# A change to a kernel

A Trainium2 kernel in raw Bass. Each change is traced through the code before it is run; then its result is given, and at the end why.

## The inputs

From the reference program:

~~~python
kernel_name = 'mk_flamingo_gated_d4_seqx_r4_6bbbd5'
~~~

The reference program's inputs, by name, type and shape:

~~~text
x: float32 [8, 256, 256]
ctx_1024: float32 [8, 77, 256]
mask_BxSxS2_bf1: bool [8, 256, 77]
g_xattn: float32 [4]
g_ffn: float32 [4]
L0_xattn_Wq: float32 [256, 256]
L0_xattn_bq: float32 [256]
L0_xattn_Wk: float32 [256, 256]
L0_xattn_bk: float32 [256]
L0_xattn_Wv: float32 [256, 256]
L0_xattn_bv: float32 [256]
L0_xattn_Wo: float32 [256, 256]
L0_xattn_bo: float32 [256]
L0_ffn_router_w: float32 [256, 8]
L0_ffn_router_b: float32 [8]
L0_ffn_sw1: float32 [256, 512]
L0_ffn_sb1: float32 [512]
L0_ffn_sw2: float32 [512, 256]
L0_ffn_sb2: float32 [256]
L0_ffn_rw1: float32 [8, 256, 512]
L0_ffn_rb1: float32 [8, 512]
L0_ffn_rw2: float32 [8, 512, 256]
L0_ffn_rb2: float32 [8, 256]
L1_xattn_Wq: float32 [256, 1024]
L1_xattn_Wkv: float32 [256, 2048]
L1_xattn_Wo: float32 [1024, 256]
L1_xattn_null_kv: float32 [2, 64]
L1_xattn_q_scale: float32 [64]
L1_xattn_k_scale: float32 [64]
L1_xattn_ln_in_g: float32 [256]
L1_xattn_ln_in_b: float32 [256]
L1_xattn_ln_ctx_g: float32 [256]
L1_xattn_ln_ctx_b: float32 [256]
L1_xattn_ln_out_g: float32 [256]
L1_xattn_ln_out_b: float32 [256]
L1_ffn_Wr: float32 [256, 8]
L1_ffn_br: float32 [8]
L1_ffn_W1: float32 [8, 256, 1024]
L1_ffn_b1: float32 [8, 1024]
L1_ffn_W2: float32 [8, 1024, 256]
L1_ffn_b2: float32 [8, 256]
L2_xattn_Wq: float32 [256, 1024]
L2_xattn_bq: float32 [1024]
L2_xattn_Wk: float32 [256, 1024]
L2_xattn_bk: float32 [1024]
L2_xattn_Wv: float32 [256, 1024]
L2_xattn_bv: float32 [1024]
L2_xattn_Wo: float32 [1024, 256]
L2_xattn_bo: float32 [256]
L2_ffn_gate_W: float32 [8, 256]
L2_ffn_gate_b: float32 [8]
L2_ffn_wi_W: float32 [1024, 256]
L2_ffn_wi_b: float32 [1024]
L2_ffn_wo_W: float32 [256, 1024]
L2_ffn_wo_b: float32 [256]
L2_ffn_lora_A: float32 [8, 4, 256]
L2_ffn_lora_B: float32 [8, 1024, 4]
L3_xattn_Wq: float32 [256, 256]
L3_xattn_bq: float32 [256]
L3_xattn_Wk: float32 [256, 256]
L3_xattn_bk: float32 [256]
L3_xattn_Wv: float32 [256, 256]
L3_xattn_bv: float32 [256]
L3_xattn_Wo: float32 [256, 256]
L3_xattn_bo: float32 [256]
L3_ffn_gate_w: float32 [8, 256]
L3_ffn_gate_bias: float32 [8]
L3_ffn_w1: float32 [8, 256, 256]
L3_ffn_w3: float32 [8, 256, 256]
L3_ffn_w2: float32 [8, 256, 256]
L3_ffn_sw1: float32 [512, 256]
L3_ffn_sw3: float32 [512, 256]
L3_ffn_sw2: float32 [256, 512]
~~~

## The kernel

This version passes the check below. Parts that the changes do not touch are left out, as marked.

~~~python
from contextlib import ExitStack
import concourse.bass as bass
import numpy as np
from concourse import mybir
F32 = mybir.dt.float32
F32R = mybir.dt.float32r
U8 = mybir.dt.uint8
I32 = mybir.dt.int32
ACT = mybir.ActivationFunctionType
ALU = mybir.AluOpType
AX = mybir.AxisListType
P = 128
NBATCH = 8
SEQ = 256
D = 256
DC = D // P
TOKENS = NBATCH * SEQ
TILES = TOKENS // P
TPB = SEQ // P
CTX = 77
# ... lines 21 to 25 left out
UNIT = 512
CHUNK = 512
CHUNKS = TOKENS // CHUNK
BLOCK = 256
BLOCKS = (2 * TOKENS + 8 * (BLOCK - 1)) // BLOCK
# ... lines 31 to 35 left out
ATTN = [
    dict(name="a0", hd=16, keys=CTX, scale=0.25, rope=False, l2norm=False, mask=None),
    dict(name="a1", hd=64, keys=CTX + 1, scale=8.0, rope=False, l2norm=True, mask=None),
    dict(name="a2", hd=64, keys=CTX, scale=0.125, rope=False, l2norm=False, mask="given"),
    dict(name="a3", hd=16, keys=CTX, scale=0.25, rope=True, l2norm=False, mask="window"),
]
FFN = [
    dict(name="f0", routed=True, shared=1, units=9, per_expert=1, experts=8, bias_rows=9, lora=0, act="gelu"),
    dict(name="f1", routed=True, shared=0, units=16, per_expert=2, experts=8, bias_rows=8, lora=0, act="relu"),
    dict(name="f2", units=2, per_expert=2, experts=8, bias_rows=1, lora=4, act="relu"),
    dict(name="f3", routed=True, shared=2, units=10, per_expert=1, experts=8, bias_rows=0, lora=0, act="silu"),
# ... lines 47 to 57 left out
class Step:
    def __init__(self, engine, sem, per=0, base=0):
        self.engine, self.t = engine, Tally(sem, per, base)
    def round(self, i):
        self.t.round(i)
    def did(self, ins):
        self.t.add(ins)
    def then(self, ins):
        self.t.add(ins)
        self.engine.wait_ge(self.t.sem, self.t.value())
# ... lines 68 to 71 left out
def build(nc, dram, out, stages):
    with ExitStack() as whole:
# ... lines 74 to 81 left out
        def resident(name, shape, dt=F32):
            return whole.enter_context(nc.sbuf_tensor(name, shape, dt))
# ... lines 84 to 89 left out
        ctxT = resident("ctx_features", [P, DC, NBATCH * CTX])
        g_all = resident("g_all", [P, 8])
        tg = resident("tg", [P, 8])
        rank = resident("ranks", [P, TILES, 8])
        stats = resident("stats", [P, TILES, 6])
        mv = resident("mv", [P, TILES, 2])
        var = resident("var", [P, TILES])
# ... lines 97 to 103 stand in the diff
        homes.update(rows_room(nc, stages))
# ... lines 105 to 114 stand in the diff
        attentions, expert_layers = stages[0::2], stages[1::2]
        assert all(kind == "a" for kind, n in attentions) and all(kind == "f" for kind, n in expert_layers)
        for (_, a), (_, f), following in zip(attentions, expert_layers, [n for kind, n in attentions[1:]] + [None]):
            with ExitStack() as pair:
# ... lines 119 to 137 left out
    for kind, n in stages:
# ... lines 139 to 160 left out
        for rows in takes:
# ... lines 162 to 165 left out
def rows_room(nc, stages):
    homes = {}
    for kind, n in stages:
        cfg = (ATTN if kind == "a" else FFN)[n]
        with ExitStack() as room:
            homes[cfg["name"], "xT"] = room.enter_context(nc.sbuf_tensor(f"{cfg['name']}_xT_home", [P, DC, TOKENS], F32))
    return homes
def query_weights(env, n):
    inner, w = HEADS * ATTN[n]["hd"], env["context_w"]
    names = ["wq"] + (["wqr"] if ATTN[n]["rope"] else [])
    first = 3 if ATTN[n]["hd"] == 16 else 1
    return {k: w[:, (first + j) * DC * inner:(first + j + 1) * DC * inner].rearrange("p (c i) -> p c i", c=DC)
            for j, k in enumerate(names)}
def rows_part(env, n, sb, xn, depth, bank, stated):
# ... lines 180 to 182 left out
    name, own = cfg["name"], cfg["l2norm"]
    xT = env["homes"][name, "xT"]
    banks, places = depth
    sems = {k: env["sem"](f"{name}r_{k}") for k in (
        "loaded", "chain", "var_done", "rstd_done", "once", "stats2", "x_normed", "x_turned", "x_out")}
    ln_in = sb("ln_in", [P, 2, DC]) if own else None
    def load(sp):
        if own:
            sp.dma_start(ln_in[:], dram[f"{name}_ln_in"]).then_inc(sems["loaded"], 16)
    def load_late(sp):
# ... lines 193 to 195 left out
        step = Step(dve, sems["chain"], base=k)
# ... lines 197 to 201 left out
    def power(pool, k, tiles):
# ... lines 203 to 258 left out
    return dict(load=load, load_late=load_late, variance=variance, power=power, normalise=normalise,
                normalise_once=normalise_once, variance_again=variance_again, normalise_again=normalise_again,
                turn=turn, turned_out=turned_out)
# ... lines 262 to 271 left out
def context_part(env, n, sb, work, weights_loaded, rows):
# ... lines 273 to 278 left out
    own, rope = cfg["l2norm"], cfg["rope"]
    HALF = NBATCH // 2 * CTX
# ... lines 281 to 284 left out
    early, loads, null, late = [], [], [], []
    if own:
# ... lines 287 to 300 left out
        source = ctxnT
    else:
# ... lines 303 to 305 left out
        source = env["ctxT"]
# ... lines 307 to 320 left out
    sems = {k: env["sem"](f"{name}c_{k}") for k in (
        "early_in", "loaded", "null_in", "weights_in", "late_in", "chain", "cleared", "k_ready", "k_out", "v_ready", "v_out",
        "shaped", "bias_scaled", "cstats", "cvar_done", "crstd_done", "ctxn_done", "ctx_turned", "ctx_out", "squares",
        "squared", "inverted", "k_normed", "kn_turned", "kn_out")}
# ... lines 325 to 334 left out
    def load_early(sp):
        for dst, src in early:
            sp.dma_start(dst, src).then_inc(sems["early_in"], 16)
    def load(sp):
        rows["load"](sp)
        for dst, src in weight_loads:
# ... lines 341 to 350 stand in the diff
            sp.dma_start(dst, src).then_inc(sems["late_in"], 16)
        for k, moved in (("early_in", early), ("weights_in", weight_loads), ("loaded", loads), ("null_in", null), ("late_in", late)):
            if moved:
                sp.wait_ge(sems[k], 16 * len(moved))
    def normalise_start(dve):
# ... lines 356 to 475 left out
    def keys_out(act):
# ... lines 477 to 480 left out
        for j, (w, c, half) in enumerate(k_list):
# ... lines 482 to 490 left out
            elif hd == 16:
                dst, bias = (kT, bk) if w is wk else (kr, bkr)
# ... lines 493 to 518 left out
                act.wait_ge(sems["null_in"], 16 * len(null))
# ... lines 520 to 546 left out
    def values_out(dve, j):
# ... lines 548 to 553 left out
        if hd == 16:
            for odd in range(2):
                pairs = lambda v: v.rearrange("p (h o d) -> p h o d", o=2, d=hd)[:, :, odd, :]
# ... lines 557 to 565 left out
        step = Step(dve, sems["chain"])
# ... lines 567 to 573 left out
        step = Step(dve, sems["chain"])
# ... lines 575 to 588 left out
        step = Step(dve, sems["chain"])
# ... lines 590 to 610 left out
    def vector(dve):
# ... lines 612 to 615 left out
        if hd == 16:
            rows["variance"](dve, 0, slice(0, TILES))
            for b in range(NBATCH):
                rows["normalise"](dve, 0, b)
# ... lines 620 to 626 stand in the diff
                clear_values=clear_values,
                between=hd == 64 and not own, value_parts=len(v_list), rows=rows)
def emit_statistics(nc, dve, source, into, stats_done, var_done, rows=P, tiles=TILES, ready=False):
# ... lines 630 to 640 left out
def front_part(env, pair, n):
# ... lines 642 to 648 left out
    def sb(nm, shape, dt=F32):
        return pair.enter_context(nc.sbuf_tensor(f"{name}_{nm}", shape, dt))
# ... lines 651 to 658 left out
    else:
# ... lines 660 to 662 left out
        HC = UNIT // P
# ... lines 664 to 675 left out
    if routed and cfg["shared"]:
        HC = UNIT // P // (2 if cfg["act"] == "silu" else 1)
# ... lines 678 to 685 left out
    sems = {k: env["sem"](f"{name}f_{k}") for k in (
        "loaded", "stored", "chain", "var_done", "rstd_done", "normed", "row_gated", "row_added", "turned", "staged",
        "routed", "logits_out")}
    step = {}
    def tiles(b):
        return slice(b * TPB, (b + 1) * TPB)
    def load(sp):
        for dst, src in loads:
# ... lines 694 to 698 left out
                sems["stored"], 16)
        sp.wait_ge(sems["loaded"], 16 * len(loads))
        if routed:
            sp.wait_ge(sems["stored"], 16 * NBATCH)
    def variance(dve, b):
        chain = step.setdefault("chain", Step(dve, sems["chain"]))
# ... lines 705 to 711 left out
    def power(pool, b):
# ... lines 713 to 767 left out
    f.update(load=load, store=store, variance=variance, power=power, normalise=normalise, turn=turn,
             turned_out=turned_out, route=route, logits_out=logits_out, turned_left=sems["staged"],
             logits_left=sems["logits_out"], gate_row=gate_row if row is not None else None, add_row=add_row)
    return f
def ffn_layer(env, scope, n, following, front):
    cfg = FFN[n]
    nc = env["nc"]
    def sb(name, shape, dt=F32):
        return scope.enter_context(nc.sbuf_tensor(f"{cfg['name']}_{name}", shape, dt))
    routed = cfg.get("routed", False)
    t = dict(front=front, last=following is None)
# ... lines 779 to 785 stand in the diff
        t["xh"], t["xl"] = (env["homes"][cfg["name"], k] for k in ("xh", "xl"))
        t["uh"] = sb("uh", [32, TOKENS], F32R)
        t["ul"] = sb("ul", [32, TOKENS], F32R)
# ... lines 789 to 794 left out
        rows = rows_part(env, following, tables, *t["rows_places"](ATTN[following]), t["stated"])
    ahead = t["ahead"] = None if following is None else context_part(env, following, tables, t["work"], False, rows)
    with nc.Block() as block:
        @block.sync
        def _(sp):
            r_sync(sp)
# ... lines 801 to 808 stand in the diff
            e_gpsimd(pool)
            if ahead:
                t["operands_left"](pool)
# ... lines 812 to 832 left out
class Choice:
    def __init__(self, env, n, sb, sems, logits):
        nc, E = env["nc"], FFN[n]["experts"]
        self.nc, self.sems, self.logits, self.rank = nc, sems, logits, env["rank"]
# ... lines 837 to 844 left out
            self.sems["shifted"], 1)
    def exponentials(self, act):
        act.wait_ge(self.sems["shifted"], 1)
        self.nc.scalar.activation(self.b[:], self.a[:], ACT.Exp).then_inc(self.sems["exped"], 1)
# ... lines 849 to 851 left out
        dve.wait_ge(self.sems["exped"], 1)
# ... lines 853 to 865 left out
def find_rows(env, scope, n, t):
    cfg = FFN[n]
    nc, dram, psum, tg = env["nc"], env["dram"], env["psum"], env["tg"]
    before, ones, counting, marks, codes = (env[k] for k in ("before", "ones", "counting", "marks", "codes"))
    name, E = cfg["name"], cfg["experts"]
    gate = tg[:, 4 + n:5 + n]
    gates, logits, rb = t["gates"], t["front"]["logits"], t["front"]["rb"]
# ... lines 873 to 880 stand in the diff
    thresholds, up_to = sb("thresholds", [P, E, 8]), sb("up_to", [P, E, E])
    block_index = sb("block_index", [P, BLOCKS, E])
# ... lines 883 to 886 left out
    expert_f, rows_f = sb("expert_f", [P, BLOCKS]), sb("rows_f", [P, 2, TILES])
    consts = [(thresholds[:], dram["thresholds"]), (up_to[:], dram["up_to"]), (block_index[:], dram["block_index"])]
    low_row = sb("low_row", [P, 2 * TILES])
    reached, sums = sb("reached", [P, 2 * TILES]), sb("sums", [P, MARKS])
# ... lines 891 to 898 stand in the diff
    def choose_two(dve, step):
        if n in (0, 3):
            choose.softmax_rows(dve, step, c)
# ... lines 902 to 909 left out
        nc.vector.tensor_tensor(oh1[:], oh1[:], oh2[:], ALU.add).then_inc(sems["chosen"], 1)
        dve.wait_ge(sems["chosen"], 1)
# ... lines 912 to 914 left out
            dve.wait_ge(sems["exped"], 1)
# ... lines 916 to 923 left out
    def place_rows(dve, step):
        pairs, wide = [P, TILES, E], [P, E, E]
        dve.wait_ge(sems["counted"], 1)
# ... lines 927 to 934 left out
        dve.wait_ge(sems["consts"], 16 * len(consts))
# ... lines 936 to 946 left out
        first = totals
        step.then(nc.vector.tensor_tensor(first[:], oh1[:], oh2[:], ALU.subtract))
# ... lines 949 to 955 stand in the diff
        nc.vector.tensor_scalar(t["block_expert"][:], expert_f[:], float(E - 1), None, ALU.min).then_inc(
            sems["blocks_done"], 1)
        t["beside"](dve, "rows")
        return first, have
    def invert_rows(dve, step):
        wide = [P, 2 * TILES, MARKS]
        rows = rows_f[:].rearrange("p k t -> p (k t)")
# ... lines 963 to 966 left out
        nc.vector.tensor_tensor(at_least[:], at_least[:], codes[:].unsqueeze(2).to_broadcast(wide), ALU.mult).then_inc(
            sems["coded"], 1)
        t["beside"](dve, "reached")
        dve.wait_ge(sems["chain"], step.t.value())
        for q in range(4):
# ... lines 972 to 974 left out
            nc.vector.tensor_tensor(same_row[:, some, :], low_row[:, some].unsqueeze(2).to_broadcast([P, 8, P]),
                                    counting[:, 0:P].unsqueeze(1).to_broadcast([P, 8, P]), ALU.is_equal).then_inc(
                                        sems["same"], 1)
        t["beside"](dve, "same")
    def decode_rows(dve, step):
# ... lines 980 to 988 stand in the diff
        first, spare = place_rows(dve, step)
        invert_rows(dve, step)
        for k, choice in enumerate((first, oh2)):
# ... lines 992 to 996 left out
    def count_chosen(pe):
        pe.wait_ge(sems["chosen"], 1)
# ... lines 999 to 1001 left out
                         stop=True).then_inc(sems["counted"], 1)
    def sum_codes(pe):
        pe.wait_ge(sems["coded"], 1)
        for j in range(2 * TILES):
            if j % 8 == 0:
                pe.wait_ge(sems["same"], j // 8 + 1)
            last = nc.tensor.matmul(psum[:, 7, 0:MARKS], same_row[:, j, :], at_least[:, j, :], start=(j == 0),
                                    stop=(j == 2 * TILES - 1))
        last.then_inc(sems["summed"], 1)
    t.update(count_chosen=count_chosen, sum_codes=sum_codes)
    return sync, vector
def choose_low_rank(env, scope, n, t):
# ... lines 1014 to 1016 left out
    def sb(nm, shape, dt=F32):
        return scope.enter_context(nc.sbuf_tensor(f"{name}_{nm}_sb", shape, dt))
    sems = {k: env["sem"](f"{name}_{k}") for k in ("chain", "shifted", "exped", "masked")}
    choose = Choice(env, n, sb, sems, t["front"]["logits"])
    um = t["um"] = sb("um", [P, TILES, 32])
    t.update(exponentials=choose.exponentials, masked=sems["masked"])
# ... lines 1023 to 1025 left out
        step = Step(dve, sems["chain"])
# ... lines 1027 to 1033 left out
def experts(env, scope, n, t):
# ... lines 1035 to 1037 left out
    HC = UNIT // P
    xT, xh, xl, uh, ul = front["xT"], t["xh"], t["xl"], t["uh"], t["ul"]
    gate = env["tg"][:, 4 + n:5 + n]
    def sb(nm, shape, dt=F32):
        return scope.enter_context(nc.sbuf_tensor(f"{name}_{nm}_sb", shape, dt))
# ... lines 1043 to 1053 left out
    sems = {k: env["sem"](f"{name}x_{k}") for k in (
        "bias_in", "lora_in", "x_high", "x_low", "w1_high", "w1_low", "w2_high", "w2_low", "lora_high", "lora_low",
        "u_turned", "u_high", "u_low", "hidden", "product", "activated", "lowered", "added", "stated")}
# ... lines 1057 to 1077 left out
    def tensor(pe):
# ... lines 1079 to 1086 left out
        def first(u, c):
# ... lines 1088 to 1158 left out
    def vector(dve):
# ... lines 1160 to 1171 left out
        def first(u, c):
# ... lines 1173 to 1203 left out
    def operands_left(engine):
        engine.wait_ge(sems["product"], 4 * U * CHUNKS + PROD0)
    def banks_left(pe):
        pe.wait_ge(sems["activated"], HC * U * CHUNKS + HC)
        pe.wait_ge(sems["added"], 4 * U * CHUNKS + ADD0)
    def stated(dve, tiles):
        dve.wait_ge(sems["stated"], tiles)
# ... lines 1211 to 1217 stand in the diff
        act.sem_inc(sems["activated"], HC)
    def vector_credits(dve):
        dve.sem_inc(sems["lowered"], LOW0)
        dve.sem_inc(sems["added"], ADD0)
    return sync, gpsimd, tensor, scalar, vector, (tensor_credits, scalar_credits, vector_credits)
# ... lines 1223 to 1229 stand in the diff
    HC = HB // 2 if silu else HB
    func = {"gelu": ACT.Gelu, "relu": ACT.Relu, "silu": ACT.Silu}[cfg["act"]]
# ... lines 1232 to 1235 left out
    SUMS_AT = FIRST - 1 if shared == 1 else 5
    COMBINED = (1, 7) if shared == 1 else (4, 12, 20)
    gate, zero = env["tg"][:, 4 + n:5 + n], env["zero"][:]
    BT = BLOCK // P
# ... lines 1240 to 1246 stand in the diff
        return scope.enter_context(nc.sbuf_tensor(f"{name}_{nm}_sb", shape, dt))
    w1 = [sb(f"w1_{k}", [P, DC, UNIT]) for k in range(DEPTH * per_expert)]
    w2 = [sb(f"w2_{k}", [P, HC, D]) for k in range(DEPTH * per_expert)]
# ... lines 1250 to 1257 left out
    block_T = [sb(f"block_T{s}", [P, DC, BLOCK]) for s in range(2)]
    block_h = [sb(f"block_h{s}", [P, DC, BLOCK], F32R) for s in range(2)]
    block_l = [sb(f"block_l{s}", [P, DC, BLOCK], F32R) for s in range(2)]
# ... lines 1261 to 1267 stand in the diff
        free = [w1[2][:].rearrange("p c i -> p (c i)"), w1[3][:].rearrange("p c i -> p (c i)"),
                w2[1][:].rearrange("p h d -> p (h d)"), w2[2][:].rearrange("p h d -> p (h d)")]
        return (lambda tile: free[tile // 4][:, tile % 4 * D:(tile % 4 + 1) * D]), (1, None), lambda b: psum[:, 7, :]
    def stated(dve, tiles):
        dve.wait_ge(sems["stated"], tiles)
    def batch_tiles(b):
        return slice(b * TPB, (b + 1) * TPB)
    flat = t["xn_all"][:].rearrange("p t d -> p (t d)")
    t["work"].update({k: flat[:, j * 1024:(j + 1) * 1024] for j, k in enumerate(("ktm0", "ktm1", "kn0", "kn1"))})
    if DEPTH == 4 and not silu:
        for k, v in (("ktm2", w2[0]), ("kn2", w2[3]), ("square", hidden[0])):
            t["work"][k] = v[:].rearrange("p h d -> p (h d)")
    sems = {k: env["sem"](f"{name}x_{k}") for k in (
# ... lines 1281 to 1287 stand in the diff
    U0, R0 = len(HEAD) * shared, len(HEAD)
    hid_ps = lambda k: psum[:, 2 * k:2 * k + 2, :].rearrange("p b (m s) -> p (b m) s", s=BLOCK)
    y_ps = [psum[:, 4 + q, 0:D] for q in range(BT)]
    turn_ps = lambda s: psum[:, 6 + s, :].rearrange("p (c s) -> p c s", c=DC)
    def run(engine, body):
        rounds = (BLOCKS - max(DEPTH, 3)) // DEPTH
        for b in range(DEPTH):
            body(b, 0, b, max(DEPTH, 3))
        with engine.Fori(1, rounds) as i:
            for s in range(DEPTH):
                body(i * DEPTH + s, i, s, max(DEPTH, 3))
        for b in range(DEPTH * rounds, BLOCKS):
            body(b, b // DEPTH, b % DEPTH, BLOCKS - 1 - b)
    def begins(b):
        return isinstance(b, int) and b == 0
# ... lines 1303 to 1309 left out
    def earlier(b, i, s):
        return (b - 1, i, s - 1) if s else (b - 1, i - 1, DEPTH - 1)
    def uses(i, s):
# ... lines 1313 to 1319 stand in the diff
            engine.wait_ge(sems[f"row_in{s}"], i * 16 + 16)
            last = nc.vector.tensor_tensor(result[s % 2][:], psum[:, 4:4 + BT, 0:D],
                                           b2_row[s][:].unsqueeze(1).to_broadcast([P, BT, D]), ALU.add)
        last.then_inc(sems["result_out"], 1)
    def sync(sp):
# ... lines 1325 to 1331 stand in the diff
            for u, unit in enumerate(units):
                k = s * per_expert + u
                if freed:
                    sp.wait_ge(sems["w2_low"], (b - DEPTH) * per_expert + (u + 1))
                sp.dma_start(w1[k][:], dram[f"{name}_w1"][unit]).then_inc(sems[f"w_in{k}"], 16)
                sp.dma_start(w2[k][:], dram[f"{name}_w2"][unit]).then_inc(sems[f"w_in{k}"], 16)
            return expert, units
        def biases(what, s):
            expert, units = what
            if b2_row:
                sp.dma_start(b2_row[s][:], dram[f"{name}_b2"][bass.ds(expert, 1), :].to_broadcast([P, D])).then_inc(
                    sems[f"row_in{s}"], 16)
            for u, unit in enumerate(units if not silu else []):
                k = s * per_expert + u
                sp.dma_start(b1[k][:], dram[f"{name}_b1"][:, bass.ds(unit, 1), :]).then_inc(sems[f"b_in{k}"], 16)
        sp.wait_ge(t["blocks_done"], 1)
        for b in range(DEPTH):
            biases(weights(b, b, False), b)
        sp.wait_ge(sems["turned"], 1)
        if t["ahead"]:
# ... lines 1352 to 1363 stand in the diff
            if shared:
                sp.wait_ge(sems["result_out"], R0 + BLOCKS + max(0, b + 1 - len(HEAD)) + RESULT0)
            sp.dma_start(env["out"][b].rearrange("(h p) d -> p h d", p=P), x[:, batch_tiles(b), :]).then_inc(
                sems["output_stored"], 16)
        sp.wait_ge(sems["output_stored"], 16 * NBATCH)
    t["store_output"] = store_output
    def gpsimd(pool):
# ... lines 1371 to 1377 stand in the diff
                column = t["token_of"][:, b * BT + h:b * BT + h + 1]
# ... lines 1379 to 1397 stand in the diff
            pe.wait_ge(sems["hidden_out"], v * OUT - OUT + HIDDEN0)
            for m in range(HB):
# ... lines 1400 to 1403 left out
        def result_products(r, terms, begin, end):
            if begin:
                pe.wait_ge(sems["result_out"], r + RESULT0)
# ... lines 1407 to 1420 left out
        def first(b, i, s, u):
# ... lines 1422 to 1450 left out
        def body(b, i, s, ahead):
            for u in range(per_expert):
                if u + 1 < per_expert:
                    first(b, i, s, u + 1)
                elif ahead:
                    first(b + 1, *later(i, s, 1), 0)
                if u == per_expert - 1 and ahead >= 2:
                    turn(b + 2, *later(i, s, 2))
                second(b, i, s, u)
# ... lines 1460 to 1471 left out
    def scalar(act):
# ... lines 1473 to 1494 left out
        def body(b, i, s, ahead):
            for u in range(per_expert):
                k, v = s * per_expert + u, b * per_expert + u
                if not silu:
                    act.wait_ge(sems[f"b_in{k}"], i * 16 + 16)
                activate(v + U0, k % 2, None if silu else b1[k])
                if u == 0 and not begins(b) and ahead >= 1:
                    take(b + 1, (s + 1) % 2)
                if silu:
                    round_hidden(v + U0, k % 2)
                if follows(ahead, u, 2):
                    round_, k2 = unit_later(i, s, u, 2)
                    act.wait_ge(sems[f"w_in{k2}"], round_ * PER_UNIT + PER_UNIT)
                    act.wait_ge(hid_ready, (v + U0) * HB + (HB + READY0))
                    nc.scalar.activation(w1h[k % 2][:], w1[k2][:], ACT.Copy).then_inc(sems["w1_high"], 1)
                if u == 0 and RESULT_ON_ACT and not begins(b):
                    take_result(act, *earlier(b, i, s))
                if W2_HIGH_ON_ACT and not (begins(b) and u == 0) and follows(ahead, u, 1):
                    round_, k1 = unit_later(i, s, u, 1)
                    act.wait_ge(sems["multiplied"], v + (U0 + MULTIPLIED0))
                    nc.scalar.activation(w2h[(k + 1) % 2][:], w2[k1][:], ACT.Copy).then_inc(sems["w2_high"], 1)
# ... lines 1516 to 1539 left out
                                       ALU.mult, ALU.add).then_inc(sems["result_out"], 1)
# ... lines 1541 to 1564 left out
    def vector(dve):
# ... lines 1566 to 1574 left out
        def body(b, i, s, ahead):
            for u in range(per_expert):
                v, q = b * per_expert + u, (s * per_expert + u) % 2
                if silu:
                    gated(dve, v + U0, q)
                    if not begins(b) and ahead >= 1:
                        split_block(b + 1, (s + 1) % 2)
                    dve.wait_ge(sems["rounded"], v + 1)
                else:
                    dve.wait_ge(sems["hidden_out"], v * OUT + (U0 * OUT + OUT + HIDDEN0))
                    nc.vector.tensor_copy(hidden_h[q][:], hidden[q][:]).then_inc(sems["rounded"], 1)
                    dve.wait_ge(sems["rounded"], v + 1)
                low(hidden_l[q], hidden[q], hidden_h[q], "lowered")
                if u == 0 and not silu and not begins(b) and ahead >= 1:
                    split_block(b + 1, (s + 1) % 2)
                if follows(ahead, u, 2):
                    dve.wait_ge(sems["w1_high"], v + 3)
                    low(w1l[q], w1[unit_later(i, s, u, 2)[1]], w1h[q], "w1_low")
                if u == 0 and not RESULT_ON_ACT and not begins(b):
                    take_result(dve, *earlier(b, i, s))
                if follows(ahead, u, 1):
                    raw = w2[unit_later(i, s, u, 1)[1]]
                    if not W2_HIGH_ON_ACT and not (begins(b) and u == 0):
                        round_, k1 = unit_later(i, s, u, 1)
                        dve.wait_ge(sems[f"w_in{k1}"], round_ * PER_UNIT + PER_UNIT)
                        dve.wait_ge(sems["multiplied"], v + (U0 + MULTIPLIED0))
                        nc.vector.tensor_copy(w2h[1 - q][:], raw[:]).then_inc(sems["w2_high"], 1)
                    dve.wait_ge(sems["w2_high"], v + 2)
# ... lines 1603 to 1614 stand in the diff
            gated(dve, 6, 0)
            shared_result(dve, 2, 4)
# ... lines 1617 to 1634 left out
            dve.wait_ge(sems["result_out"], R0 + BLOCKS + RESULT0)
        combined = 0
        for k, b in enumerate(TAIL):
            shared_block(b, U0 + BLOCKS * per_expert + k * shared)
            if k:
                dve.wait_ge(sems["result_out"], R0 + BLOCKS + k + 1 + RESULT0)
# ... lines 1641 to 1643 left out
            combined = until
        ahead = t["ahead"] if t["ahead"] and t["ahead"]["between"] else None
# ... lines 1646 to 1650 left out
                ahead["rows"]["variance"](dve, j // 4 - 1, batch_tiles(j // 4 - 1))
            if ahead and j >= 8 and j % 4 == 0:
                ahead["rows"]["normalise"](dve, j // 4 - 2, j // 4 - 2)
        if not t["last"]:
            dve.wait_ge(sems["combined"], 2 * TILES)
            nc.vector.bn_stats(env["stats"][:, TILES - 1, :], x[:, TILES - 1, :]).then_inc(sems["stated"], 1)
        if ahead:
            ahead["rows"]["variance"](dve, NBATCH - 1, batch_tiles(NBATCH - 1))
# ... lines 1659 to 1661 left out
    def operands_left(engine):
        engine.wait_ge(sems["multiplied"], UNITS + MULTIPLIED0)
    def banks_left(pe):
# ... lines 1665 to 1671 stand in the diff
    def scalar_credits(act):
        act.sem_inc(sems["hidden_out"], HIDDEN0)
        act.sem_inc(sems["turned_out"], 2)
    def vector_credits(dve):
        dve.sem_inc(sems["result_out"], RESULT0)
        dve.sem_inc(sems["block_low"], 2)
    return sync, gpsimd, tensor, scalar, vector, (tensor_credits, scalar_credits, vector_credits)
def attention_layer(env, scope, n, front):
# ... lines 1680 to 1685 left out
    def sb(nm, shape, dt=F32):
        return scope.enter_context(nc.sbuf_tensor(f"{name}_{nm}_sb", shape, dt))
# ... lines 1688 to 1695 left out
def first_rows_and_keys(env, scope, n):
# ... lines 1697 to 1699 left out
    def sb(name_, shape, dt=F32):
        return scope.enter_context(nc.sbuf_tensor(f"{name}_{name_}", shape, dt))
    sems = {k: env["sem"](f"{name}s_{k}") for k in ("stated", "tables_in", "iota_made", "iota_out", "chain", "ctx_in", "wk_in", "wv_in", "ident_in", "rank_in",
                                                    "gates_in", "made", "tanhed")}
    x_in = [env["sem"](f"{name}s_x_in{b}") for b in range(NBATCH)]
    before, ones, counting, marks, codes = (env[k] for k in ("before", "ones", "counting", "marks", "codes"))
    position = sb("position", [P, 1])
    xn = sb("xn", [P, TILES, D])
    rows = rows_part(env, n, sb, lambda tile: xn[:, tile, :], (2, None), lambda b: psum[:, b % 2, :],
                     lambda dve, tiles: dve.wait_ge(sems["stated"], tiles))
    here = context_part(env, n, sb, {}, True, rows)
    weights = context_weights(env, n)
    batch_tiles = lambda b: slice(b * TPB, (b + 1) * TPB)
    with nc.Block() as block:
# ... lines 1714 to 1719 left out
            sp.dma_start(env["ctxT"][:], dram["ctxT"]).then_inc(sems["ctx_in"], 16)
# ... lines 1721 to 1726 left out
            sp.dma_start(before[:], dram["before"]).then_inc(sems["tables_in"], 16)
# ... lines 1728 to 1768 left out
        def _(dve):
            here["key_scales"](dve)
            for b in range(NBATCH + 1):
                if b < NBATCH:
                    dve.wait_ge(x_in[b], 16)
                    for tile in range(b * TPB, (b + 1) * TPB):
                        nc.vector.bn_stats(env["stats"][:, tile, :], x[:, tile, :]).then_inc(sems["stated"], 1)
# ... lines 1776 to 1779 left out
                here["values_out"](dve, j)
            step = Step(dve, sems["chain"])
# ... lines 1782 to 1787 stand in the diff
    cfg = ATTN[n]
    nc, dram, psum, x, ident, tg = env["nc"], env["dram"], env["psum"], env["x"], env["ident"], env["tg"]
# ... lines 1790 to 1794 left out
    HALF = HEADS // 2
# ... lines 1796 to 1801 left out
    def sb(nm, shape, dt=F32):
        return scope.enter_context(nc.sbuf_tensor(f"{name}_{nm}_sb", shape, dt))
# ... lines 1804 to 1806 left out
    shifted = None if own else [sb(f"shifted{i}", [P, HALF, keys]) for i in range(2)]
# ... lines 1808 to 1889 left out
    uses = []
# ... lines 1891 to 1920 left out
    with nc.Block() as block:
# ... lines 1922 to 2048 left out
        def _(act):
            def queries_out(b, j):
# ... lines 2051 to 2065 left out
                for s in range(2):
                    c = (2 * j + s) % NC
                    turned = rope and j >= NQ // 2
                    dst = (qr if turned else q_raw) if rope else qT[b % 2]
# ... lines 2070 to 2146 left out
        if small:
            @block.gpsimd
            def _(pool):
                def shift(g):
                    pool.wait_ge(sems["topped"], g + 1)
                    dst = split(shifted[g % 2])
# ... lines 2153 to 2213 left out
        def _(dve):
            step = Step(dve, sems["chain"])
            def soft(g):
# ... lines 2217 to 2229 left out
                dst, source = split(shifted[g % 2]), s4
                if mask:
# ... lines 2232 to 2235 left out
                    source = dst
# ... lines 2237 to 2305 left out
            def sum_squares(h):
# ... lines 2307 to 2310 left out
                first = 2 * (h % 2)
# ... lines 2312 to 2434 left out
def kernel(**inputs):
# ... lines 2436 to 2439 left out
    for name, v in layout(inputs).items():
        arrays[f"in_{name}"] = v
        dram[name] = nc.dram_tensor(f"in_{name}", v.shape, mybir.dt.from_np(v.dtype), kind="ExternalInput").ap()
# ... lines 2443 to 2445 left out
~~~

## The check

Each version is built for the chip and then run in the instruction-level simulator with its race detector on. The run must end, and the outputs must be finite and agree with the reference within bounds. A version can fail by a data race, a semaphore race, a deadlock, NaN or inf, wrong values, a read of memory that it has not written, or a refusal by the build. The simulator fills memory that was never written with NaN and refuses most reads of bytes that still belong to an earlier tile.

## Change 1, to the kernel above

~~~diff
--- before.py
+++ after.py
@@ -97,7 +97,7 @@
         rstd = resident("rstd", [P, TILES])
         before, ones = resident("before", [P, P]), resident("ones", [P, P])
         counting, marks = resident("counting", [P, P + 1]), resident("marks", [P, MARKS])
-        codes = resident("codes", [P, 2 * TILES])
+        codes, pads = resident("codes", [P, 2 * TILES]), resident("pads", [P, 2 * BLOCKS])
         context_w = resident("context_w", [P, 4 * DC * D * 2])
         homes = shared_room(nc, stages)
         resident("arena", [P, ARENA])
@@ -105,10 +105,11 @@
         resident("rows_room", [P, DC * TOKENS])
         env = dict(nc=nc, context_w=context_w, homes=homes, dram=dram, sem=sem, psum=psum, x=x, ident=ident, half=half, zero=zero, half32=half32, ctxT=ctxT, tg=tg,
                    rank=rank, stats=stats, mv=mv, var=var, rstd=rstd, before=before, ones=ones, counting=counting,
-                   marks=marks, codes=codes)
+                   marks=marks, codes=codes, pads=pads)
         if any(kind == "f" and FFN[n].get("routed") for kind, n in stages):
             env["normed_x"] = nc.dram_tensor("normed_x", (TOKENS, D), F32, kind="Internal").ap()
-            env["sorted_y"] = nc.dram_tensor("sorted_y", (BLOCKS * BLOCK, D), F32, kind="Internal").ap()
+            env["slots"] = nc.dram_tensor("slots", (2 * TOKENS + BLOCKS * BLOCK, D), F32, kind="Internal").ap()
+            env["primed"] = nc.dram_tensor("primed", (2 * P, D), F32, kind="Internal").ap()
         env["context_ready"] = False
         env["out"] = out
         env["g_all"] = g_all
@@ -341,10 +342,11 @@
             sp.dma_start(dst, src).then_inc(sems["weights_in"], 16)
         for dst, src in loads:
             sp.dma_start(dst, src).then_inc(sems["loaded"], 16)
+    def load_null(sp):
+        for dst, src in null:
+            sp.dma_start(dst, src).then_inc(sems["null_in"], 16)
     def load_late(sp):
         rows["load_late"](sp)
-        for dst, src in null:
-            sp.dma_start(dst, src).then_inc(sems["null_in"], 16)
         if hd == 64:
             sp.wait_ge(sems["v_ready"], len(v_list))
         for dst, src in late:
@@ -620,7 +622,7 @@
             narrow_keys(dve)
             for j in range(len(v_list)):
                 values_out(dve, j)
-    return dict(own=own, load_early=load_early, load=load, load_late=load_late, normalise_start=normalise_start,
+    return dict(own=own, load_early=load_early, load=load, load_null=load_null, load_late=load_late, normalise_start=normalise_start,
                 normalise_power=normalise_power, normalise_apply=normalise_apply, turn=turn, turned_out=turned_out,
                 gpsimd=gpsimd, tensor=tensor, scalar=scalar, vector=vector, values_out=values_out,
                 all_keys=all_keys, keys_left=keys_left, value_products=value_products, key_scales=key_scales,
@@ -779,7 +781,6 @@
     if routed:
         t["xn_all"] = front["xn_all"]
         t["gates"] = sb("gates", [P, TILES, cfg["experts"]])
-        t["rows"] = sb("rows", [P, 2 * TILES], I32)
         t["chosen_gates"] = sb("chosen_gates", [P, 2, TILES])
         t["block_expert"] = sb("block_expert", [P, BLOCKS], I32)
     else:
@@ -801,8 +802,11 @@
             e_sync(sp)
             if ahead:
                 t["operands_left"](sp)
+                ahead["load_null"](sp)
+                t["slots_left"](sp)
                 ahead["load_late"](sp)
             else:
+                t["slots_left"](sp)
                 t["store_output"](sp)
         @block.gpsimd
         def _(pool):
@@ -873,8 +877,8 @@
     def sb(nm, shape, dt=F32):
         return scope.enter_context(nc.sbuf_tensor(f"{name}_{nm}_sb", shape, dt))
     sems = {k: env["sem"](f"{name}_{k}") for k in (
-        "consts", "chain", "shifted", "exped", "coded", "same", "summed", "table_done", "chosen", "counted",
-        "rows_done", "blocks_done")}
+        "consts", "chain", "shifted", "exped", "coded", "same", "summed", "table_done", "slots_done", "chosen", "counted",
+        "blocks_done")}
     choose = Choice(env, n, sb, sems, logits)
     a, b, c, oh1, oh2 = choose.a, choose.b, choose.c, choose.oh1, choose.oh2
     m2 = choose.m2
@@ -891,8 +895,9 @@
     source, wrapped = sb("source", [P, 2 * BLOCKS]), sb("wrapped", [P, 2 * BLOCKS])
     at_least = env["homes"][name, "at_least"]
     same_row = t["xn_all"][:].rearrange("p t d -> p (t d)").rearrange("p (j r) -> p j r", r=P)
-    t["token_of"] = sb("token_of", [P, 2 * BLOCKS], I32)
-    t.update({k: sems[k] for k in ("rows_done", "blocks_done", "table_done")}, exponentials=choose.exponentials)
+    t["token_of"], t["slot_of"] = sb("token_of", [P, 2 * BLOCKS], I32), sb("slot_of", [P, 2 * BLOCKS], I32)
+    unfilled = sb("unfilled", [P, 2 * BLOCKS])
+    t.update({k: sems[k] for k in ("blocks_done", "table_done", "slots_done")}, exponentials=choose.exponentials)
     def sync(sp):
         for dst, src in consts:
             sp.dma_start(dst, src).then_inc(sems["consts"], 16)
@@ -949,7 +954,6 @@
         for k, choice in enumerate((first, oh2)):
             step.then(nc.vector.tensor_tensor(have[:], other[:], choice[:], ALU.mult))
             step.then(nc.vector.tensor_reduce(rows_f[:, k, :], have[:], AX.X, ALU.add))
-        nc.vector.tensor_copy(t["rows"][:], rows_f[:].rearrange("p k t -> p (k t)")).then_inc(sems["rows_done"], 1)
         step.then(nc.vector.tensor_tensor(past[:], block_index[:], ends[:].unsqueeze(1).to_broadcast([P, BLOCKS, E]),
                                           ALU.is_ge))
         step.then(nc.vector.tensor_reduce(expert_f[:], past[:], AX.X, ALU.add))
@@ -980,9 +984,12 @@
         dve.wait_ge(sems["summed"], 1)
         step.then(nc.vector.tensor_copy(sums[:], psum[:, 7, 0:MARKS]))
         step.then(nc.vector.tensor_tensor(source[:], sums[:, 0:MARKS - 1], sums[:, 1:MARKS], ALU.subtract))
+        step.did(nc.vector.tensor_scalar(unfilled[:], source[:], 0.0, None, ALU.is_equal))
         step.then(nc.vector.tensor_scalar(source[:], source[:], -1.0, 0.0, ALU.add, ALU.max))
         step.then(nc.vector.tensor_scalar(wrapped[:], source[:], float(TOKENS), -float(TOKENS), ALU.is_ge, ALU.mult))
         nc.vector.tensor_tensor(t["token_of"][:], source[:], wrapped[:], ALU.add).then_inc(sems["table_done"], 1)
+        step.then(nc.vector.tensor_tensor(unfilled[:], unfilled[:], env["pads"][:], ALU.mult))
+        nc.vector.tensor_tensor(t["slot_of"][:], source[:], unfilled[:], ALU.add).then_inc(sems["slots_done"], 1)
     def vector(dve):
         step = Step(dve, sems["chain"])
         choose_two(dve, step)
@@ -1211,7 +1218,8 @@
     def rows_places(attention):
         ring = h32[:].rearrange("p h s -> p (h s)")
         return (lambda tile: ring[:, tile % 8 * D:(tile % 8 + 1) * D]), (2, 4), lambda b: psum[:, b % 2, :]
-    t.update(operands_left=operands_left, banks_left=banks_left, stated=stated, rows_places=rows_places)
+    t.update(operands_left=operands_left, banks_left=banks_left, stated=stated, rows_places=rows_places,
+             slots_left=lambda sp: None)
     def tensor_credits(pe):
         pe.sem_inc(sems["product"], PROD0)
     def scalar_credits(act):
@@ -1223,7 +1231,7 @@
 def routed_experts(env, scope, n, t):
     cfg = FFN[n]
     nc, dram, psum, x, ident = env["nc"], env["dram"], env["psum"], env["x"], env["ident"]
-    xs, ys = env["normed_x"], env["sorted_y"]
+    xs, slots = env["normed_x"], env["slots"]
     name, per_expert = cfg["name"], cfg["per_expert"]
     HB = UNIT // P
     silu = cfg["act"] == "silu"
@@ -1240,7 +1248,6 @@
     DEPTH = 4 // per_expert
     ROWS_IN = 16 * BT
     own = own_follows(n)
-    RING = 8 if own else 16
     W2_HIGH_ON_ACT = True
     RESULT_ON_ACT = not cfg["bias_rows"]
     def sb(nm, shape, dt=F32):
@@ -1261,7 +1268,10 @@
     hidden = [sb(f"hidden{s}", [P, HC, BLOCK]) for s in range(2)]
     silus = [sb(f"silus{s}", [P, HC, BLOCK]) for s in range(2)] if silu else None
     result = [sb(f"result{s}", [P, BT, D]) for s in range(2)]
-    gathered = [w1[j // 4][:].rearrange("p c i -> p (c i)")[:, j % 4 * D:(j % 4 + 1) * D] for j in range(RING)]
+    whole = result + block_T + [v[:, k:k + BT, :] for v in w2[0:0 if own else len(w2)] for k in range(0, HC, BT)]
+    pairs = [v[:].rearrange("p a d -> p (a d)").rearrange("p (h d) -> p h d", d=D) for v in whole]
+    pairs += [v[:, c, :].rearrange("p (h d) -> p h d", d=D) for v in w1[0:2 if own else len(w1)] for c in range(DC)]
+    RING = min(len(pairs), 2 * NBATCH)
     def rows_places(attention):
         if not attention["l2norm"]:
             return (lambda tile: t["xn_all"][:, tile, :]), (4, None), lambda b: psum[:, b % 4, :]
@@ -1281,7 +1291,7 @@
         ["stated", "output_stored", *(f"row_in{s}" for s in range(DEPTH)), "turned", "turned_out", "hidden_out", "multiplied", "result_out",
          "combined", "silu_out", "rows_in0", "hid_ready", "w1_high", "w1_low", "w2_high", "w2_low",
          "block_low", "rounded", "lowered", "rows_in1", "stored0", "stored1"]
-        + [f"{kind}_in{k}" for k in range(DEPTH * per_expert) for kind in "wb"] + [f"gathered{k}" for k in range(RING)])}
+        + [f"{kind}_in{k}" for k in range(DEPTH * per_expert) for kind in "wb"] + [f"slot_in{k}" for k in range(RING)])}
     OUT = 1 if silu else HB
     MULTIPLIED0, HIDDEN0, RESULT0, STORED0, READY0 = 2, 2 * OUT, 1, 16, 2 * HB
     hid_ready = sems["hid_ready"]
@@ -1313,7 +1323,7 @@
         return i * (DEPTH // 2) + s // 2
     def take_result(engine, b, i, s):
         engine.wait_ge(sems["multiplied"], b * per_expert + (per_expert + U0 + MULTIPLIED0))
-        engine.wait_ge(sems[f"stored{s % 2}"], uses(i, s) * 16 + STORED0)
+        engine.wait_ge(sems[f"stored{s % 2}"], uses(i, s) * (16 * BT) + STORED0)
         if RESULT_ON_ACT:
             last = nc.scalar.activation(result[s % 2][:], psum[:, 4:4 + BT, 0:D], ACT.Copy)
         else:
@@ -1325,7 +1335,7 @@
         if own:
             t["ahead"]["load_early"](sp)
         for s in range(2):
-            sp.dma_start(ys[s * BLOCK:s * BLOCK + P, :], env["ctxT"][:, 0, 0:D]).then_inc(sems[f"stored{s}"], 16)
+            sp.dma_start(env["primed"][s * P:(s + 1) * P, :], env["ctxT"][:, 0, 0:D]).then_inc(sems[f"stored{s}"], 16)
         def weights(b, s, freed):
             expert = sp.value_load(t["block_expert"][0:1, bass.ds(b, 1)], min_val=0, max_val=cfg["experts"] - 1)
             units = [expert * per_expert + u for u in range(per_expert)]
@@ -1352,12 +1362,23 @@
             t["ahead"]["load"](sp)
         def body(b, i, s, ahead):
             what = weights(b + DEPTH, s, True) if ahead >= DEPTH else None
-            sp.wait_ge(sems["result_out"], b + (R0 + 1 + RESULT0))
-            sp.dma_start(ys[bass.ds(b * BLOCK, BLOCK), :].rearrange("(h p) d -> p h d", p=P),
-                         result[s % 2][:]).then_inc(sems[f"stored{s % 2}"], 16)
             if what:
                 biases(what, s)
         run(sp, body)
+        for s in range(2):
+            sp.wait_ge(sems[f"stored{s}"], STORED0 + 16 * BT * len(range(s, BLOCKS, 2)))
+        for j in range(RING):
+            load_slots(sp, j)
+    def load_slots(sp, j):
+        b, k = divmod(j, 2)
+        first = k * TOKENS + b * SEQ
+        sp.dma_start(pairs[j % RING], slots[first:first + SEQ, :].rearrange("(h p) d -> p h d", p=P)).then_inc(
+            sems[f"slot_in{j % RING}"], 16)
+    def slots_left(sp):
+        for j in range(RING, 2 * NBATCH):
+            b, k = divmod(j - RING, 2)
+            sp.wait_ge(sems["combined"], (b * TPB + TPB - 1) * 2 + k + 1)
+            load_slots(sp, j)
     def store_output(sp):
         for b in range(NBATCH):
             sp.wait_ge(sems["combined"], (b + 1) * 2 * TPB)
@@ -1371,7 +1392,7 @@
         if own:
             t["ahead"]["normalise_power"](pool)
         pool.wait_ge(t["table_done"], 1)
-        for b in range(BLOCKS):
+        def gather(b):
             if b >= 2:
                 pool.wait_ge(sems["turned"], b - 1)
             for h in range(BT):
@@ -1379,19 +1400,21 @@
                 nc.gpsimd.indirect_dma_start(block_rows[b % 2][:, h, :], None, xs,
                                              bass.IndirectOffsetOnAxis(ap=column, axis=0)).then_inc(
                                                  sems[f"rows_in{b % 2}"], 16)
-        for s in range(2):
-            pool.wait_ge(sems[f"stored{s}"], STORED0 + 16 * len(range(s, BLOCKS, 2)))
+        def scatter(b):
+            pool.wait_ge(sems["result_out"], b + (R0 + 1 + RESULT0))
+            for h in range(BT):
+                column = t["slot_of"][:, b * BT + h:b * BT + h + 1]
+                nc.gpsimd.indirect_dma_start(slots, bass.IndirectOffsetOnAxis(ap=column, axis=0),
+                                             result[b % 2][:, h, :], None).then_inc(sems[f"stored{b % 2}"], 16)
+        for b in range(4):
+            gather(b)
+        pool.wait_ge(t["slots_done"], 1)
+        for b in range(BLOCKS):
+            if b + 4 < BLOCKS:
+                gather(b + 4)
+            scatter(b)
         rows = t["ahead"]["rows"] if t["ahead"] and t["ahead"]["between"] else None
-        for j in range(2 * TILES):
-            if j >= RING:
-                pool.wait_ge(sems["combined"], j - RING + 1)
-            if rows and j >= 8 and j % 4 == 0:
-                rows["power"](pool, j // 4 - 2, batch_tiles(j // 4 - 2))
-            col = (j % 2) * TILES + j // 2
-            nc.gpsimd.indirect_dma_start(gathered[j % RING], None, ys,
-                                         bass.IndirectOffsetOnAxis(ap=t["rows"][:, col:col + 1], axis=0)).then_inc(
-                                             sems[f"gathered{j % RING}"], 16)
-        for b in range(NBATCH - 2 if rows else NBATCH, NBATCH):
+        for b in range(NBATCH if rows else 0):
             rows["power"](pool, b, batch_tiles(b))
     def tensor(pe):
         def hidden_products(v, q, terms):
@@ -1603,12 +1626,13 @@
                     low(w2l[1 - q], raw, w2h[1 - q], "w2_low")
         def combine(j):
             tile, k = divmod(j, 2)
-            dve.wait_ge(sems[f"gathered{j % RING}"], 16 * (j // RING + 1))
+            pair = tile // TPB * 2 + k
+            dve.wait_ge(sems[f"slot_in{pair % RING}"], 16 * (pair // RING + 1))
             if j:
                 dve.wait_ge(sems["combined"], j)
             if j and k == 0 and not t["last"]:
                 nc.vector.bn_stats(env["stats"][:, tile - 1, :], x[:, tile - 1, :]).then_inc(sems["stated"], 1)
-            nc.vector.scalar_tensor_tensor(x[:, tile, :], gathered[j % RING],
+            nc.vector.scalar_tensor_tensor(x[:, tile, :], pairs[pair % RING][:, tile % TPB, :],
                                            t["chosen_gates"][:, k, tile:tile + 1], x[:, tile, :],
                                            ALU.mult, ALU.add).then_inc(sems["combined"], 1)
         if silu:
@@ -1665,7 +1689,8 @@
         pe.wait_ge(sems["hidden_out"], UNITS * OUT + HIDDEN0)
         pe.wait_ge(sems["result_out"], RESULTS + RESULT0)
         pe.wait_ge(sems["turned_out"], BLOCKS + 2)
-    t.update(operands_left=operands_left, banks_left=banks_left, stated=stated, rows_places=rows_places)
+    t.update(operands_left=operands_left, banks_left=banks_left, stated=stated, rows_places=rows_places,
+             slots_left=slots_left)
     def tensor_credits(pe):
         pe.sem_inc(sems["multiplied"], MULTIPLIED0)
         pe.sem_inc(hid_ready, READY0)
@@ -1782,6 +1807,8 @@
             dve.wait_ge(sems["iota_out"], 1)
             step.did(nc.vector.tensor_scalar(marks[:], counting[:, 0:MARKS], float(P), None, ALU.mult))
             step.then(nc.vector.tensor_scalar(position[:], counting[:, P:P + 1], 1.0, None, ALU.add))
+            step.then(nc.vector.tensor_scalar(env["pads"][:], marks[:, 0:2 * BLOCKS], float(2 * TOKENS - 1), position[:],
+                                              ALU.add, ALU.add))
             step.then(nc.vector.tensor_scalar(codes[:], counting[:, 0:2 * TILES], float(P), position[:], ALU.mult, ALU.add))
             step.then(nc.vector.tensor_scalar(counting[:, 0:P], counting[:, 0:P], -float(P), None, ALU.add))
 def attend(env, scope, n, t, front):
~~~

### Trace

1. Hunks in order.
   - `build`: adds resident `pads` [128, 2*BLOCKS]. DRAM `sorted_y` is replaced by `slots` (2*TOKENS + BLOCKS*BLOCK rows) and `primed` (256 rows).
   - `context_part`: the null loads move from `load_late` to a new `load_null`.
   - `ffn_layer`: drops `t["rows"]`; sync calls `load_null` and `slots_left`.
   - `find_rows`: drops `rows_done`; adds `slot_of`, `unfilled` and `slots_done`.
   - `experts`: `slots_left` is a no-op lambda.
   - `routed_experts`: `gathered` becomes `pairs` over result, block_T, w2 and w1, with semaphores `slot_in{k}`. `take_result` counts 16*BT per use of a result buffer. The sync body loses its `result_out` wait and its store.
   - Pool: interleaves gathers with indirect scatters. `combine` reads `pairs`.
   - First attention: writes `pads`.

2. Are the sizes and indices right? BLOCKS = (4096 + 2040)//256 = 23, so `slots` has 4096 + 5888 = 9984 rows. `pads` is `marks + 4095 + position`. With marks = 128c and position = p+1, as the names and `codes` indicate, that is 4096 + 128c + p, at most 4096 + 5760 + 127 = 9983. That is the last row.

3. Are the scatter indices unique, and is every row that is read written? A filled entry has code 128j+p+1, so `source` becomes 128j+p, in 0..4095. This is choice k times 2048 plus the token. An empty entry has `source` 0, `unfilled` 1 and its own pad row. The Trainium skill's DMA page requires unique indices within one scatter, and these are. `load_slots` reads `k * TOKENS + b * SEQ` for 256 rows, only rows that some pair owns. The index arithmetic closes here.

4. Is the `unfilled` chain ordered? `step.did` writes `unfilled` from `source`, and the next instruction overwrites `source` in place. Both are VectorE, a write after a read; the skill's VectorE page describes the pipe drain between ops that are held back, and gives hazards only for reads after writes. The later multiply comes after `step.then` waits that count the `did`, so it reads finished bytes. `slots_done` follows the last write, and Pool waits for it before any scatter. Nothing wrong appears here.

5. Does `stored` count correctly? The priming DMA gives 16 and each block gives 2*16 = 32. With DEPTH 4, b=0 waits for 16, b=2 for 1*32+16 = 48, and b=22 (i=5, s=2, uses 11) for 368. Before block 22, eleven even blocks were scattered: 16 + 352 = 368. The final sync wait for s=0 is 16 + 32*12 = 400, for s=1 it is 16 + 32*11 = 368. These agree.

6. Can Pool deadlock? Iteration b issues `gather(b+4)`, which needs `turned >= b+3`. PE turns block b+2 in body b before `second(b)`. `scatter(b)` then needs result b, which is taken in body b+1 and needs `stored` of block b-2, scattered two iterations earlier. PE body b+2 needs the rows of b+4, which are gathered ahead of `scatter(b)`. For b=0: `turned >= 3` comes from body 0, then result 0 from body 1, whose turn(3) uses rows gathered before the loop. No cycle shows in the printed lines.

7. The removed sync lines: what else did `sp.wait_ge(sems["result_out"], b + (R0 + 1 + RESULT0))` order? The old body ran `weights(b + DEPTH, s, True)`, then this wait, then the store, then `biases(what, s)`. The new body runs `biases` straight after `weights`. `biases` overwrites `b2_row[s]` and `b1[k]`, the buffers used by block b, with values for block b+DEPTH.

8. Does the wait in `weights` still cover them? It is `sp.wait_ge(sems["w2_low"], (b - DEPTH) * per_expert + (u + 1))`, called with b+DEPTH, so `w2_low >= b*per_expert + u + 1`. For f0 (per_expert 1, DEPTH 4, gelu, bias_rows 9), body b=1 waits for `w2_low >= 2`.

9. When does `w2_low` reach 2? The VectorE body makes the operands for the next unit: under `follows(ahead, u, 1)` it waits `w2_high >= v + 2` and runs `low(w2l[1 - q], raw, w2h[1 - q], "w2_low")`. At v=0 that is unit 1's w2. So the second increment comes from VectorE body 0. Before it in that body, VectorE waited only for `hidden_out` of unit 0, for its own `rounded` copy and for w1/w2 split work. Unit 1's activation has no place in that chain.

10. Who reads the buffers later? ACT body 1 waits `b_in1 >= 16` and calls `activate(v + U0, k % 2, None if silu else b1[k])`, reading `b1[1]`. Result 1 is taken in body 2 through `earlier(b, i, s)`, where `take_result` reads `b2_row[s][:].unsqueeze(1)`. f0 has bias rows, so RESULT_ON_ACT is false and VectorE does this after its `w2_low` for unit 1.

11. Does any other printed wait hold sync back? `value_load` of `block_expert` reads a finished table, and the w1/w2 `dma_start` calls do not wait. The bias DMAs for block 5 can therefore be issued while unit 1 has not been activated and result 1 has not been added.

12. A middle trip, b=9 (i=2, s=1): `w2_low >= 10` is produced in VectorE body 8. Sync then writes `b1[1]` and `b2_row[1]` for block 13, while ACT reads `b1[1]` in body 9 and VectorE reads `b2_row[1]` in body 10. The last such trip, b=18, has the same gap. The priming, `stored` and Pool waits never act on sync inside this loop; its `stored` wait stands after `run`.

13. Could the DMA's own latency order them? The skill's DMA page gives ordering only through a completion semaphore that the issuer waits on; latency is not an order. The reader's waits, `b_in1 >= 16` and `row_in1 >= i*16+16`, are lower bounds that a later increment leaves satisfied, so they do not stop the overwrite. The earlier bias load is not itself waited on by sync before the next one raises the same semaphore, so a semaphore complaint is a secondary possibility.

14. Remaining places. `load_slots` starts after both `stored` totals, hence after all routed results; some lines on shared tail use of these buffers are left out. `combine` uses pair = tile//2*2+k, and a reload of pair j waits for `combined` through the last tile of pair j-RING, consistent with 2*tile+k+1. `load_null` keeps the `operands_left` wait before it.

15. Weighing: index values, counts and the Pool order hold. The deleted `result_out` wait was also the guard for reusing the bias buffers, and the remaining `w2_low` wait falls before the last readers of both. The fault recurs throughout the first routed layer. The forecast is an unordered DMA write against the ACT read of `b1` or the VectorE read of `b2_row`, reported as a data race; wrong values or a semaphore report rank behind it.

Verdict before the run: it fails with a data race (chance of passing: 5 in 100).

### Result

The version failed with a data race.

~~~text
RaceCondition: Single-core race (core 0)
READ(f0_b1_0_sb) without proper synchronization with prior op WRITE(f0_b1_0_sb) that updates f0x_b_in0 to 32, but this READ only waited on f0x_b_in0 >= 16. The prior op is SDMA packets on HWDGE queue of SP (qSPDynamicHW) engines 0,1,2,3,4,5,6,7,8,9,10,11,12,13,14,15 (#66 on engine 0).
Prior Instruction I-2295 :  SP DMACopy out=[dt.float32@f0_b1_0_sb_set:[[4, 128], [1, 4]], R64[SP_bcreg0_lo:SP_bcreg0_hi]] in=[dt.float32@in_f0_b1_set:R[SP_tmp_2293][[36, 128], [1, 4]], R64[SP_bcreg0_lo:SP_bcreg0_hi]] queue=qSPDynamicHW mode=Copy oob_is_err=True cce_op=AluOpType.bypass single_packet=False ant_dge_precooked=True  update:S[f0x_b_in0]+=16
Current Instruction I-4437 : ACT Activation wait:S[f0x_hid_ready]>=30 out=[dt.float32@f0_hidden0_sb_set:[[1024, 128], [1, 256]]] in=[dt.float32@psum_set:[[4096, 128], [1, 256]], dt.float32@f0_b1_0_sb_set:[[4, 128], [1, 1]], 1, 0] func=ActivationFunctionType.Gelu  update:S[f0x_hidden_out]++1
~~~

## Trying a fix

Steps 7 to 10 found this fault. The write raising `f0x_b_in0` to 32 is block 4's bias load. The ACT read counted only 16, so it belongs to block 0. `b2_row` lost the same guard. Bias reuse again needs the `result_out` wait; the removed store does not.

~~~diff
--- before.py
+++ after.py
@@ -1364,4 +1364,5 @@
             what = weights(b + DEPTH, s, True) if ahead >= DEPTH else None
             if what:
+                sp.wait_ge(sems["result_out"], b + (R0 + 1 + RESULT0))
                 biases(what, s)
         run(sp, body)
~~~

Result b comes after the matmuls of block b, which follow its activations, and `take_result` itself reads `b2_row`. The wait therefore stands after the last reader of both bias buffers. Result b needs no bias of block b + DEPTH, and Pool's scatters do not wait on sync, so no cycle appears. The remaining risk is a second fault in the moved null loads or in the reuse of `result`, `block_T`, `w1` and `w2` as `pairs`, partly behind left-out lines. Chance of passing: 77 in 100.

The patched version stopped with an error in the simulator.

~~~text
RuntimeError: Attempt to update semaphore #135 f0x_stored0 in software dma but it must start at 0 and instead its value is 16
~~~

### A second try, on top of the first

The run reports no bias race; a second fault shows, not foreseen in the first forecast. Semaphore `f0x_stored0` stands at 16 when a software DMA is to raise it. The 16 comes from change 1's priming copy to `primed`, issued by `sp`, a hardware queue. Formerly `sp` also issued the stores. Change 1 moved those to `scatter` on Pool, where the DMAs are software-generated, and left the priming on `sp`. The Trainium skill's DMA page asks for zero at a semaphore's first DMA use. The same holds for `stored1`. A repair has to supply the credit of 16 from Pool's own DMA. Setting `STORED0` to 0 would instead give, at DEPTH 2, a register-held wait for 0 in the first trip of the loop. Pool priming keeps every count.

~~~diff
--- before.py
+++ after.py
@@ -1335,6 +1335,4 @@
         if own:
             t["ahead"]["load_early"](sp)
-        for s in range(2):
-            sp.dma_start(env["primed"][s * P:(s + 1) * P, :], env["ctxT"][:, 0, 0:D]).then_inc(sems[f"stored{s}"], 16)
         def weights(b, s, freed):
             expert = sp.value_load(t["block_expert"][0:1, bass.ds(b, 1)], min_val=0, max_val=cfg["experts"] - 1)
@@ -1393,4 +1391,6 @@
         if own:
             t["ahead"]["normalise_power"](pool)
+        for s in range(2):
+            pool.dma_start(env["primed"][s * P:(s + 1) * P, :], env["ctxT"][:, 0, 0:D]).then_inc(sems[f"stored{s}"], 16)
         pool.wait_ge(t["table_done"], 1)
         def gather(b):
~~~

Both `stored` semaphores now start at zero and are raised by Pool's DMAs alone, so the refusal should go. The totals stay 400 and 368. Result 0 waits for 16 before scatter 0 is issued, so the priming and the scatters are ordered, and likewise for result 1. New risks are a plain and an indirect software DMA sharing a semaphore, and the scatters into `slots`, which the simulator had not yet run; a race report there is possible. Chance of passing: 68 in 100.

The patched version passed the check.

The pass confirms both repairs together, in the simulator and not on a chip; no run tested the Pool priming without the restored wait. The patch cures both faults. The second try says that a repair has to take the credit of 16 from Pool's own DMA; that is too strict. The rule asks that the semaphore be 0 when the first software DMA raises it, and Pool priming is one way to meet that. The scatters into `slots` stay on Pool. Sync again waits for result b before it goes on to the next body's weight loads, an overlap given up. In silu layer `f3`, which has no bias rows, `biases` should load nothing (the lines that make `b2_row` are left out), so there the wait is more order than needed.

## Why change 1 failed

Two rules decide the case. By the Trainium skill's DMA page the DMA engines wait on no semaphore; any such wait happens on the issuing sequencer, before dispatch. So a buffer that other engines read may be loaded again only when something orders the last read before the load's issue, here a wait on `sp`. The deleted `result_out` wait stood before `biases` and gave that: a result follows its block's activations, and adding it is the `b2_row` read.

The same page asks that a semaphore be 0 at its first DMA use. The simulator applies this to software DMAs. Before the change no software DMA raised the `stored` semaphores: `sp` issued both the priming and the stores, and Pool only waited. Once Pool raises them, no credit from a DMA of `sp` may stand there before Pool's first DMA; the patch lets Pool's own DMA give it.

A run on a chip can go wrong too: without the bias guard, Gelu could use another expert's bias (not run).

The trace in hindsight. The forecast was right, by the right cause. Steps 7 to 10 decided it. The trace worked body 1 (`b1[1]`, block 5); the message shows the same gap one body earlier, `b1[0]` with block 4. Recounted: 9984 rows, last pad 9983, `stored` totals 400 and 368, `w2_low >= 10` at b = 9, last trip b = 18.

The trace missed the second fault. Step 5 counted the priming and the scatters on one semaphore, and the counts hold, but it did not ask which kind of DMA raises it. The semaphore report that step 13 ranked second concerned the bias loads and was not shown; the refusal over `f0x_stored0` is another matter.

The `b2_row` race of step 10 was not shown either; in the patched version the restored wait stands before `biases` and covers it. Step 14 left the shared tail's use of the buffers open, as lines left out; the patched version passed with that use unchanged.

To carry over. When a store moves to another engine and its wait is deleted with it, list every later write on the old queue that the wait also held back, here the bias loads, and check that a remaining wait, or another order, puts each buffer's last reader before the write. Then list every increment of the store's semaphore, and check that a software DMA finds it at 0 at its first use.
